# A change to a kernel

A Trainium2 kernel in raw Bass. Each change is traced through the code before it is run; then its result is given, and at the end why.

## The inputs

The reference program's inputs, by name, type and shape:

~~~text
L0_attn_x: float32 [16, 256, 128]
L0_attn_a_log: float32 [128, 16]
L0_attn_b: float32 [128, 16]
L0_attn_c: float32 [128, 16]
L0_attn_dt_w: float32 [128, 128]
L0_attn_dt_b: float32 [128]
L0_attn_conv_w: float32 [128, 1, 3]
L0_attn_conv_b: float32 [128]
L0_ffn_ln_g: float32 [128]
L0_ffn_ln_b: float32 [128]
L0_ffn_Wq: float32 [128, 1024]
L0_ffn_Wk: float32 [128, 1024]
L0_ffn_Wv: float32 [128, 1024]
L0_ffn_q_scale: float32 [16, 1, 64]
L0_ffn_k_scale: float32 [16, 1, 64]
L0_ffn_Wo: float32 [1024, 128]
L0_ffn_gate_w: float32 [128, 8]
L0_ffn_gate_b: float32 [8]
L0_ffn_w1: float32 [8, 128, 512]
L0_ffn_b1: float32 [8, 512]
L0_ffn_w2: float32 [8, 512, 128]
L0_ffn_b2: float32 [8, 128]
~~~

## The kernel

This version passes the check below. Parts that the changes do not touch are left out, as marked.

~~~python
from contextlib import ExitStack
import numpy as np
import concourse.bass as bass
from concourse import mybir
from concourse.alu_op_type import AluOpType as ALU
F32 = mybir.dt.float32
F16 = mybir.dt.float16
BF16 = mybir.dt.bfloat16
ACT = mybir.ActivationFunctionType
AX = mybir.AxisListType
NSEQ, SEQ, D = 16, 256, 128
P = 128
T = SEQ // P
H, DH = 16, 64
HD = H * DH
NE, FF = 8, 512
FC = FF // P
DS = 16
# ... lines 19 to 22 left out
NJ = 4 * T
NT = 5 * T
WS = 64.0
LN_EPS, L2_EPS = 1e-5, 1e-12
QK_SCALE = 10.0
DT_MIN, DT_MAX = 0.001, 0.1
# ... lines 29 to 31 left out
KN = 4
# ... lines 33 to 35 left out
def build(nc, x, a_log, b, c, dt_w, dt_b, conv_w, conv_b, ln_g, ln_b, Wq, Wk, Wv, q_scale, k_scale,
          Wo, gate_w, gate_b, w1, b1, w2, b2, out):
    ctx = ExitStack()
    with ctx:
# ... lines 40 to 48 left out
        wh = sb("wh", [P, 3 * HD], F16)
        wl = sb("wl", [P, 3 * HD], F16)
        w1h = sb("w1h", [P, NE * FF], F16)
        w1l = sb("w1l", [P, NE * FF], F16)
# ... lines 53 to 56 left out
        dtwT = sb("dtwT", [P, D])
        b1r = sb("b1r", [NE * FC, P])
        b1c = sb("b1c", [P, NE * FC])
        cols = sb("cols", [P, 8])
# ... lines 61 to 76 left out
        xin = sb("xin", [P, T, D])
        xn = sb("xn", [P, T, D])
        z = sb("z", [P, T, D])
# ... lines 80 to 91 left out
        raw = sb("raw", [P, NJ, 512])
        sq = sb("sq", [P, 2, 512])
        ssq = sb("ssq", [P, NJ * 8])
        nve = sb("nve", [P, NJ * 8])
        nln = sb("nln", [P, NJ * 8])
        ny = sb("ny", [P, NJ * 8])
        nu = sb("nu", [P, NJ * 8])
        nw = sb("nw", [P, NJ * 8])
        nr = sb("nr", [P, NJ * 8])
        Qs = sb("Qs", [P, T, H // 2, 4, DH], F16)
        Kh = sb("Kh", [P, T, H, 2, DH], F16)
        Kl = sb("Kl", [P, T, HD], F16)
        QT = sb("QT", [P, H, SEQ], F16)
        KT = sb("KT", [P, H, SEQ], F16)
        KL = sb("KL", [P, H // 2, SEQ], F16)
        Vh = sb("Vh", [P, T, HD], F16)
        Vl = sb("Vl", [P, T, HD], F16)
# ... lines 109 to 115 left out
        On = sb("On", [P, 2, T, GH * DH])
        OT = sb("OT", [P, HD // P, SEQ])
# ... lines 118 to 125 left out
        z2 = sb("z2", [P, T, D])
# ... lines 127 to 136 left out
        hid = sb("hid", [P, 2, FC, SEQ])
        acc = sb("acc", [P, T, D])
        aexp = sb("aexp", [P, DS, SEQ])
# ... lines 140 to 153 left out
        er = sb("er", [P, T])
        e1 = sb("e1", [P, T, D])
        e2 = sb("e2", [P, T, D])
        xy = sb("xy", [P, T, D])
        fin = sb("fin", [P, T, D])
# ... lines 159 to 166 stand in the diff
        sum_b = bank[4:6]
        misc_b = bank[6:8]
        names = """d_small d_w d_w1 d_w2 d_wo d_rows x_loaded xres_loaded fin_free
            const_pool const_vec w_high w_low w1_high w1_low setup_tr setup_vec setup_act
            g_vec g_act g_tr
            qk_ready qk_raw qk_sq qk_sum qc_done q_norm q_hi q_lo n_vec n_act k_norm k_hi k_lo
# ... lines 173 to 179 left out
        S = {n: sem(n) for n in names}
        (d_small, d_w, d_w1, d_w2, d_wo, d_rows, x_loaded, xres_loaded, fin_free,
         const_pool, const_vec, w_high, w_low, w1_high, w1_low, setup_tr, setup_vec, setup_act,
         g_vec, g_act, g_tr,
         qk_ready, qk_raw, qk_sq, qk_sum, qc_done, q_norm, q_hi, q_lo, n_vec, n_act, k_norm, k_hi, k_lo,
# ... lines 185 to 199 left out
        def bodies(eng, prologue, body, tail):
            prologue()
            body(0, older=False, old=False, new=True, newer=True)
            body(1, older=False, old=True, new=True, newer=True)
            with eng.Fori(2, NSEQ - 2) as i:
                body(i, older=True, old=True, new=True, newer=True)
            body(NSEQ - 2, older=True, old=True, new=True, newer=False)
            body(LAST, older=True, old=True, new=False, newer=False)
            tail()
        def from_one(eng, semaphore, value):
            if not isinstance(value, int) or value > 0:
                eng.wait_ge(semaphore, value)
        def pt_copied(s, h):
            on_act = sum(n in PT_ACT for n in range(h + 1))
# ... lines 214 to 219 stand in the diff
            def load_x(s):
                if not isinstance(s, int) or s > 0:
                    sp.wait_ge(g_vec, (s - 1) * KG + 10)
                sp.dma_start(xin[:, :, :], tiles(x[s])).then_inc(x_loaded, 16)
            def load_xres(s):
                if not isinstance(s, int) or s > 0:
                    sp.wait_ge(xb_done, s)
                sp.dma_start(xres[:, :, :], tiles(x[s])).then_inc(xres_loaded, 16)
# ... lines 228 to 237 stand in the diff
                for n, src in enumerate((ln_g, ln_b, dt_b, conv_b)):
                    sp.dma_start(cols[:, n:n + 1], src.unsqueeze(1)).then_inc(d_small, 16)
                sp.dma_start(cols[:, 4:7], conv_w.rearrange("p a k -> p (a k)")).then_inc(d_small, 16)
                sp.dma_start(grow[:, :], ln_g.partition_broadcast(P)).then_inc(d_small, 16)
                sp.dma_start(brow[:, :], ln_b.partition_broadcast(P)).then_inc(d_small, 16)
                sp.dma_start(gbrow[:, :], gate_b.partition_broadcast(P)).then_inc(d_small, 16)
                sp.dma_start(crow[:, :], q_scale.rearrange("h a d -> (h a d)").partition_broadcast(P)
# ... lines 245 to 260 stand in the diff
                    store_out(i - 2)
            def tail():
                store_out(LAST - 1)
                store_out(LAST)
                sp.wait_ge(fin_free, 16 * (NSEQ + 1))
            bodies(sp, prologue, body, tail)
        @block.tensor
        def _(pe):
            mm, tr = nc.tensor.matmul, nc.tensor.transpose
            def turn(s):
                pe.wait_ge(g_vec, s * KG + 20)
                for t in range(T):
                    tr(misc_b[0][:, t * P:(t + 1) * P], xn[:, t, :], ident[:, :])
                for t in range(T):
                    last = tr(misc_b[0][:, SEQ + t * P:SEQ + (t + 1) * P], z[:, t, :], ident[:, :])
                last.then_inc(g_tr, 1)
            def split(dst, s, t, w0, ready):
                hi, lo = hTh[:, t * P:(t + 1) * P], hTl[:, t * P:(t + 1) * P]
                mm(dst, hi, wh[:, w0:w0 + 512], start=True, stop=False)
                mm(dst, lo, wh[:, w0:w0 + 512], start=False, stop=False)
                mm(dst, hi, wl[:, w0:w0 + 512], start=False, stop=True).then_inc(ready, 1)
            def project(s, j):
                if j == 0:
                    pe.wait_ge(g_vec, (s + 1) * KG)
                if j >= 2:
                    pe.wait_ge(qk_raw, s * NJ + j - 1)
                t, w = divmod(j, 4)
                split(misc_b[j % 2][:, :], s, t, w * 512, qk_ready)
            def project_v(s, j):
                if j == 0:
                    pe.wait_ge(qk_raw, (s + 1) * NJ)
                    from_one(pe, o_vec, (s - 1) * KO)
                if j >= 2:
                    pe.wait_ge(v_lo, s * 2 * T + j - 1)
                t, w = divmod(j, 2)
                split(misc_b[j % 2][:, :], s, t, 2 * HD + w * 512, v_ready)
            def turn_qk(s, n):
                if n < 4:
                    pe.wait_ge(k_hi, s * 2 * T + n + 1)
                elif n < 8:
                    pe.wait_ge(q_lo, s * 2 * T + n - 3)
                else:
                    pe.wait_ge(k_lo, s * 2 * T + 2 * (n - 7))
                if n >= 2:
                    pe.wait_ge(t_done, s * NT + n - 1)
                dst = turn_b[n % 2][:, :].bitcast(F16)
                for m in range(8):
                    if n < 8:
                        t, h = (n % 4) // 2, (n % 2) * 8 + m
                    if 4 <= n < 8:
                        src = Qs[:, t, h // 2, 2 * (h % 2):2 * (h % 2) + 2, :].rearrange("p a d -> p (a d)")
                    elif n < 4:
                        src = Kh[:, t, h, :, :].rearrange("p a d -> p (a d)")
                    else:
                        src = Kl[:, n - 8, m * P:(m + 1) * P]
                    last = tr(dst[:, m * P:(m + 1) * P], src, ident16[:, :])
                last.then_inc(t_ready, 1)
            def scores(s, h, before):
                if h == 0:
                    pe.wait_ge(t_done, (s + 1) * NT)
                if h < 2 and before:
                    pe.wait_ge(gelu_done, (s - 1) * NE * FC - 2 * (1 - h))
                if h >= 2:
                    pe.wait_ge(ex_done, s * 2 * H + 2 * (h - 1))
                o, p0 = score_b[h % 2], DH * (h % 2)
                for t in range(T):
# ... lines 327 to 330 left out
                    mm(dst, q[p0:p0 + DH, :], KL[p0:p0 + DH, h // 2, 0:keys], start=False, stop=False)
                    last = mm(dst[:, t * P:keys], identb[:, :], maskb[:, :], start=False, stop=True)
                last.then_inc(sc_ready, 1)
            def turn_p(s, h):
                pe.wait_ge(p_lo, s * H + h + 1)
                dst = turn_b[h % 2][:, :].bitcast(F16)
                for n, src in enumerate((Ph, Pl)):
# ... lines 338 to 341 left out
            def weigh(s, h, before):
# ... lines 343 to 353 left out
                for t in range(T):
                    dst = sum_b[g % 2][:, (t * GH + h % GH) * DH:(t * GH + h % GH + 1) * DH]
                    terms = [(a, kb) for kb in range(t + 1) for a in ((0, Vh), (0, Vl), (1, Vh))]
                    for n, ((half, v), kb) in enumerate(terms):
                        last = mm(dst, PT[:, h % 2, half, t + kb, :], v[:, kb, h * DH:(h + 1) * DH],
# ... lines 359 to 367 left out
            def output(s, part, before=True):
                o0, o1 = misc_b
                if part < T:
                    t = part
# ... lines 372 to 375 left out
                    for m in range(HD // P):
                        last = mm(sum_b[1][:, t * P:(t + 1) * P], OT[:, m, t * P:(t + 1) * P],
                                  wos[:, m, :], start=(m == 0), stop=(m == HD // P - 1))
                    if t == T - 1:
                        last.then_inc(wo_ready, 1)
                elif part == 2:
# ... lines 382 to 386 left out
                elif part == 3:
# ... lines 388 to 392 left out
                elif part == 4:
# ... lines 394 to 403 left out
            def expert_up(s, e):
                if e == 0:
                    pe.wait_ge(o_vec, s * KO + 13)
                for q in (2 * e, 2 * e + 1):
                    if q >= 2:
                        pe.wait_ge(gelu_done, s * NE * FC + 2 * (q - 1))
                    for m in range(2):
                        f = (2 * q + m) * P
                        dst = score_b[q % 2][:, m * SEQ:(m + 1) * SEQ]
                        mm(dst, w1h[:, f:f + P], h2h[:, :], start=True, stop=False)
                        mm(dst, w1h[:, f:f + P], h2l[:, :], start=False, stop=False)
                        last = mm(dst, w1l[:, f:f + P], h2h[:, :], start=False, stop=True)
                    last.then_inc(w1_ready, 1)
            def expert_down(s, e):
                pe.wait_ge(gelu_done, s * NE * FC + FC * (e + 1))
                if e >= 2:
                    pe.wait_ge(acc_done, s * NE * T + T * (e - 1))
                for t in range(T):
                    for m in range(FC):
                        last = mm(sum_b[e % 2][:, t * P:(t + 1) * P], hid[:, e % 2, m, t * P:(t + 1) * P],
                                  w2s[:, e * FC + m, :], start=(m == 0), stop=(m == FC - 1))
                    last.then_inc(w2_ready, 1)
            def step_sizes(s):
                pe.wait_ge(c_vec, s * KC + 3)
                pe.wait_ge(v_lo, (s + 1) * 2 * T)
                mm(misc_b[1][:, 0:SEQ], dtwT[:, :], xf[:, :], start=True, stop=True).then_inc(dt_ready, 1)
# ... lines 430 to 435 left out
            def heads(i, k, old, older):
                if 1 <= k < H:
                    scores(i, k, older)
                if 5 <= k < H + 5:
                    weigh(i, k - 5, older)
                if 3 <= k < H + 3:
                    turn_p(i, k - 3)
                if k in (10, 14, 18):
                    turn_o(i, (k - 10) // GH)
                if k == 21:
# ... lines 446 to 468 stand in the diff
                for k in range(H + 1):
                    heads(i, k, old, older)
                    if old and k in (1, 2):
                        output(i - 1, k - 1, older)
                    if old and k == 4:
                        turn_y(i - 1)
                    if old and k == 7:
                        output(i - 1, 2)
                    if new and 2 <= k < 2 + NJ:
# ... lines 478 to 480 left out
                    if old and k == 10:
                        if new:
                            pe.wait_ge(qk_raw, (i + 2) * NJ - 1)
                        output(i - 1, 3)
                    if old and k == 14:
                        if new:
                            pe.wait_ge(qk_raw, (i + 2) * NJ)
# ... lines 488 to 490 left out
                    if old and k == 15:
# ... lines 492 to 495 left out
                if old:
                    pe.wait_ge(ex_done, (i + 1) * 2 * H)
                for m in range(NE + 2):
                    for k in (H + 1 + 2 * m, H + 2 + 2 * m):
                        heads(i, k, old, older)
                        if old and k % 2 == 1 and m < NE:
# ... lines 502 to 507 stand in the diff
                        expert_down(i - 1, m - 1)
                    if new and m == 3:
                        project_v(i + 1, 2)
                        project_v(i + 1, 3)
                    if new and 2 <= m < 7:
                        turn_qk(i + 1, 2 * m - 4)
                        turn_qk(i + 1, 2 * m - 3)
                    if new and m == 6:
                        if newer:
                            pe.wait_ge(v_lo, (i + 2) * 2 * T)
                            turn(i + 2)
                        step_sizes(i + 1)
            def tail():
# ... lines 521 to 523 left out
                for part in range(2, 4):
                    output(LAST, part)
# ... lines 526 to 534 left out
        def _(act):
            fn = nc.scalar.activation
# ... lines 537 to 540 left out
            def inverse_root(semaphore, at, src, ln, dst, eps):
                fn(ln, src, ACT.Ln, bias=eps).then_inc(semaphore, 1)
                act.wait_ge(semaphore, at + 1)
                fn(dst, ln, ACT.Exp, scale=-0.5).then_inc(semaphore, 1)
            def norm(s, n):
                act.wait_ge(g_vec, s * KG + (4, 14)[n])
                inverse_root(g_act, s * KGA + 2 * n, gmv[:, :, 1], gln[:, :], gy[:, :], eps_ln[:, :])
            def copy_raw(s, j):
                act.wait_ge(qk_ready, s * NJ + j + 1)
                fn(raw[:, j, :], misc_b[j % 2][:, :], ACT.Copy).then_inc(qk_raw, 1)
            def norm_qk(s):
                act.wait_ge(qk_sum, (s + 1) * NJ)
                inverse_root(n_act, s * 2, ssq[:, :], nln[:, :], ny[:, :], eps_l2[:, :])
            def v_high(s, j):
                t, w = divmod(j, 2)
                act.wait_ge(v_ready, s * 2 * T + j + 1)
                if j == 0:
                    from_one(act, pv_done, s * H)
                fn(Vh[:, t, w * 512:(w + 1) * 512], misc_b[j % 2][:, :], ACT.Copy,
                   scale=1.0 / WS).then_inc(v_hi, 1)
            def copy_turned(s, n):
                act.wait_ge(t_ready, s * NT + n + 1)
                dst, src = turned(n)
                fn(dst, src, ACT.Copy).then_inc(t_done, 1)
            def k_high(s, n):
                t, w = divmod(n, 2)
                act.wait_ge(k_norm, s * 2 * T + n + 1)
# ... lines 568 to 573 stand in the diff
            def copy_output(s):
                act.wait_ge(wo_ready, s + 1)
                fn(z2[:, :, :].rearrange("p t d -> p (t d)"), sum_b[1][:, 0:SEQ], ACT.Copy).then_inc(wo_copied, 1)
            def gate_exps(s):
                act.wait_ge(o_vec, s * KO + 17)
                for t in range(T):
                    fn(ge[:, t, :], gl[:, t, :], ACT.Exp, accum_out=gs[:, t:t + 1]).then_inc(o_act, 1)
            def exps(s, h):
                act.wait_ge(mx_done, (s * H + h + 1) * T)
                if h < 3:
                    from_one(act, p_lo, s * H)
                else:
                    act.wait_ge(p_lo, s * H + h - 2)
                for t in range(T):
                    keys = (t + 1) * P
                    fn(P32[:, h % 3, t * P:t * P + keys], score_b[h % 2][:, t * P:t * P + keys], ACT.Exp,
                       bias=mx[:, h % 2, t:t + 1],
                       accum_out=rs[:, h // GH, t, h % GH:h % GH + 1]).then_inc(ex_done, 1)
            def copy_pt(s, h):
                act.wait_ge(pt_ready, s * H + h + 1)
                from_one(act, pv_done, s * H + h - 1)
                fn(PT[:, h % 2, :, :, :].rearrange("p a b q -> p (a b q)"),
                   turn_b[h % 2][:, :].bitcast(F16)[:, 0:6 * P], ACT.Copy).then_inc(pt_act, 1)
            def copy_ot(s, g):
                act.wait_ge(ot_ready, s * NG + g + 1)
                if g == 0:
                    from_one(act, wo_ready, s)
                fn(OT[:, 2 * g:2 * g + 2, :].rearrange("p m q -> p (m q)"), sum_b[g % 2][:, :],
                   ACT.Copy).then_inc(ot_done, 1)
            def decay(s, d):
                if d == 0:
                    act.wait_ge(c_vec, s * KC + 5)
                fn(aexp[:, d, :], dt[:, :], ACT.Exp, scale=negA[:, d:d + 1]).then_inc(a_done, 1)
            def step_tanh(s):
                act.wait_ge(dt_ready, s + 1)
                fn(th[:, :], misc_b[1][:, 0:SEQ], ACT.Tanh, bias=half_dtb[:, :], scale=0.5
                   ).then_inc(tanh_done, 1)
            def gelus(s, e):
                for q in (2 * e, 2 * e + 1):
# ... lines 613 to 615 left out
                    for m in range(2):
                        f = 2 * q + m
                        fn(hid[:, e % 2, f % FC, :], score_b[q % 2][:, m * SEQ:(m + 1) * SEQ],
                           ACT.Gelu_apprx_tanh, bias=b1c[:, f:f + 1], scale=1.0 / WS).then_inc(gelu_done, 1)
            def last_norm(s):
                act.wait_ge(e_vec, s * KE + 4)
                inverse_root(e_act, s * 2, emv[:, :, 1], eln[:, :], ey[:, :], eps_ln[:, :])
            def prologue():
                with_exp_and_ln()
# ... lines 625 to 653 stand in the diff
            def heads(i, k):
                if k - 4 in PT_ACT:
                    copy_pt(i, k - 4)
                if k in (11, 15, 19):
                    copy_ot(i, (k - 11) // GH)
                if k == 21:
                    copy_ot(i, NG - 1)
            def body(i, older, old, new, newer):
                for k in range(H + 1):
# ... lines 663 to 665 left out
                    if new and 3 <= k < 3 + NJ:
                        copy_raw(i + 1, k - 3)
                    heads(i, k)
                    if old and k == 3:
# ... lines 670 to 672 left out
                    if newer and k == 3:
                        norm(i + 2, 0)
                    if old and k == 4:
                        root_o(i - 1)
                    if newer and k == 10:
                        norm(i + 2, 1)
                    if old and k == 12:
                        gate_exps(i - 1)
                    if new and k == 12:
# ... lines 682 to 687 stand in the diff
                    if new and 1 <= m < 3:
                        k_high(i + 1, 2 * m - 2)
                        k_high(i + 1, 2 * m - 1)
                    if new and 3 <= m < 8:
                        copy_turned(i + 1, 2 * m - 6)
                        copy_turned(i + 1, 2 * m - 5)
                    for k in (H + 1 + 2 * m, H + 2 + 2 * m):
                        heads(i, k)
                    if old and m < NE:
# ... lines 697 to 707 left out
                    gelus(LAST, e)
                with_exp_and_ln()
                last_norm(LAST)
            bodies(act, prologue, body, tail)
# ... lines 712 to 721 stand in the diff
                nc.gpsimd.tensor_tensor(raw[:, 4 * t + w, :], raw[:, 4 * t + w, :],
                                        crow[:, w * 512:(w + 1) * 512], ALU.mult).then_inc(qc_done, 1)
            def q_low(s, n):
                t, w = divmod(n, 2)
                pool.wait_ge(q_hi, s * 2 * T + n + 1)
                pair = Qs[:, t, 4 * w:4 * w + 4, :, :]
# ... lines 728 to 753 stand in the diff
                                        ).then_inc(p_lo, 1)
            def x_bias(s):
                pool.wait_ge(xres_loaded, 16 * (s + 1))
                from_one(pool, xy_done, s)
                nc.gpsimd.tensor_tensor(xb[:, :, :], xres[:, :, :],
                                        brow[:, :].unsqueeze(1).broadcast_to([P, T, D]), ALU.add
                                        ).then_inc(xb_done, 1)
            def prologue():
# ... lines 762 to 765 left out
                                        base=0, pattern=[[-1, P]], channel_multiplier=1
                                        ).then_inc(const_pool, 1)
                nc.gpsimd.affine_select(out=mask[:, :], in_=mask[:, :], compare_op=ALU.is_ge, fill=MASKED,
                                        base=0, pattern=[[-1, P]], channel_multiplier=1
# ... lines 770 to 788 stand in the diff
                        x_bias(i - 1)
                    if new and 4 <= k < 4 + NJ:
                        square(i + 1, k - 4)
                    if 2 <= k:
                        p_low(i, k - 2)
                if new:
                    for n in range(2 * T):
                        k_unit(i + 1, n)
                    for n in range(2 * T):
                        q_scaled(i + 1, n)
# ... lines 799 to 802 left out
                    for n in range(2 * T):
                        k_low(i + 1, n)
# ... lines 805 to 808 left out
        def _(dve):
            V = nc.vector
            def root_step(n, semaphore, done, root_ready, ve, y0, a, b_, dst, src, eps):
                if n == 0:
                    dve.wait_ge(semaphore, done)
                    V.tensor_scalar(ve, src, eps, None, ALU.add).then_inc(semaphore, 1)
                    dve.wait_ge(*root_ready)
                    dve.wait_ge(semaphore, done + 1)
                    V.scalar_tensor_tensor(a, y0, -0.5, ve, ALU.mult, ALU.mult).then_inc(semaphore, 1)
                elif n == 1:
                    dve.wait_ge(semaphore, done + 2)
                    V.tensor_tensor(b_, a, y0, ALU.mult).then_inc(semaphore, 1)
                else:
                    dve.wait_ge(semaphore, done + 3)
                    V.scalar_tensor_tensor(dst, b_, 1.5, y0, ALU.add, ALU.mult).then_inc(semaphore, 1)
# ... lines 824 to 826 left out
            def aggregate(semaphore, done, st6, mv):
                dve.wait_ge(semaphore, done)
# ... lines 829 to 831 left out
            def normalise(semaphore, done, dst, src, mv, r):
                dve.wait_ge(semaphore, done)
                for t in range(T):
                    V.tensor_scalar(dst[:, t, :], src(t), mv[:, t, 0:1], r[:, t:t + 1],
                                    ALU.subtract, ALU.mult).then_inc(semaphore, 1)
            def g_step(s, n):
                at = s * KG
                if n < 12:
                    src = (lambda t: xin[:, t, :]) if n < 6 else (lambda t: xn[:, t, :])
                    at += 10 * (n // 6)
                if n in (0, 6):
                    if n == 0:
                        dve.wait_ge(x_loaded, 16 * (s + 1))
                    else:
                        dve.wait_ge(g_vec, at)
                    stats(g_vec, src, gst)
                elif n in (1, 7):
                    aggregate(g_vec, at + 2, gst, gmv)
                elif n in (2, 3, 4, 8, 9, 10):
                    root_step(n % 6 - 2, g_vec, at + 4, (g_act, s * KGA + 2 + 2 * (n // 6)), gve[:, :],
                              gy[:, :], gu[:, :], gw[:, :], gr[:, :], gmv[:, :, 1], LN_EPS)
                elif n in (5, 11):
                    normalise(g_vec, at + 8, (xn, z)[n // 6], src, gmv, gr)
                elif n == 12:
                    dve.wait_ge(g_tr, s + 1)
                    V.tensor_copy(xnT[:, 1:SEQ + 1], misc_b[0][:, 0:SEQ]).then_inc(g_vec, 1)
                    V.tensor_scalar(hT[:, :], misc_b[0][:, SEQ:2 * SEQ], lng, lnb, ALU.mult, ALU.add
                                    ).then_inc(g_vec, 1)
                elif n == 13:
                    dve.wait_ge(g_vec, at + 22)
                    V.tensor_copy(hTh[:, :], hT[:, :]).then_inc(g_vec, 1)
                else:
                    dve.wait_ge(g_vec, at + 23)
                    V.tensor_tensor(hTl[:, :], hT[:, :], hTh[:, :], ALU.subtract).then_inc(g_vec, 1)
            def qk_sums(s, j):
                dve.wait_ge(qk_sq, s * NJ + j + 1)
                V.tensor_reduce(ssq[:, j * 8:(j + 1) * 8], sq[:, j % 2, :].rearrange("p (h d) -> p h d", d=DH),
                                AX.X, ALU.add).then_inc(qk_sum, 1)
            def q_high(s, n):
                t, w = divmod(n, 2)
                dve.wait_ge(q_norm, s * 2 * T + n + 1)
                V.tensor_copy(Qs[:, t, 4 * w:4 * w + 4, 0:4:3, :],
                              raw[:, 4 * t + w, :].rearrange("p (a h d) -> p a h d", h=2, d=DH)).then_inc(q_hi, 1)
            def norm_step(s, n):
                if n == 0:
                    dve.wait_ge(qk_sum, (s + 1) * NJ)
                from_zero = s * KN
                if n == 0:
                    V.tensor_scalar(nve[:, :], ssq[:, :], L2_EPS * WS * WS, None, ALU.add).then_inc(n_vec, 1)
                    dve.wait_ge(n_act, s * 2 + 2)
                    dve.wait_ge(n_vec, from_zero + 1)
                    V.scalar_tensor_tensor(nu[:, :], ny[:, :], -0.5, nve[:, :], ALU.mult, ALU.mult
                                           ).then_inc(n_vec, 1)
                elif n == 1:
                    dve.wait_ge(n_vec, from_zero + 2)
                    V.tensor_tensor(nw[:, :], nu[:, :], ny[:, :], ALU.mult).then_inc(n_vec, 1)
                else:
                    dve.wait_ge(n_vec, from_zero + 3)
                    V.scalar_tensor_tensor(nr[:, :], nw[:, :], 1.5, ny[:, :], ALU.add, ALU.mult
                                           ).then_inc(n_vec, 1)
# ... lines 892 to 897 left out
            def maxima(s, h):
                dve.wait_ge(sc_ready, s * H + h + 1)
# ... lines 900 to 902 left out
            def p_high(s, h):
                dve.wait_ge(ex_done, s * 2 * H + 2 * h + 2)
                from_one(dve, pt_ready, s * H + h - 1)
                V.tensor_copy(Ph[:, h % 2, :], P32[:, h % 3, :]).then_inc(p_hi, 1)
            def copy_pt(s, h):
                dve.wait_ge(pt_ready, s * H + h + 1)
# ... lines 909 to 911 left out
            def inverse_sums(s, g):
                dve.wait_ge(ex_done, s * 2 * H + 2 * GH * (g + 1))
                V.reciprocal(rr[:, g % 2, :], rs[:, g, :, :].rearrange("p t h -> p (t h)")).then_inc(rr_done, 1)
            def divide(s, g):
                dve.wait_ge(rr_done, s * NG + g + 1)
                dve.wait_ge(pv_done, s * H + GH * (g + 1))
# ... lines 918 to 921 left out
            def o_step(s, n):
# ... lines 923 to 942 left out
                elif n == 8:
                    dve.wait_ge(o_vec, at + 12)
                    V.tensor_tensor(h2l[:, :], h2T[:, :], h2h[:, :], ALU.subtract).then_inc(o_vec, 1)
# ... lines 946 to 961 left out
                elif n == 13:
                    dve.wait_ge(o_vec, at + 18)
                    for t in range(T):
                        V.tensor_scalar(gate[:, t, 0:NE], ge[:, t, :], grs[:, t:t + 1], None, ALU.mult
# ... lines 966 to 973 left out
            def add_expert(s, e, t):
# ... lines 975 to 980 left out
                V.scalar_tensor_tensor(acc[:, t, :], sum_b[e % 2][:, t * P:(t + 1) * P],
                                       gate[:, t, e:e + 1], acc[:, t, :], ALU.mult, ALU.add
                                       ).then_inc(acc_done, 1)
            def convolve(s, n):
                if n == 0:
                    V.tensor_scalar(cv[:, 0, :], xnT[:, 1:SEQ + 1], cols[:, 5:6], cb, ALU.mult, ALU.add
                                    ).then_inc(c_vec, 1)
                else:
                    dve.wait_ge(c_vec, s * KC + n)
                    V.scalar_tensor_tensor((cv[:, 1, :], xf[:, :])[n - 1], xnT[:, 2 * n - 2:2 * n - 2 + SEQ],
                                           cols[:, 2 * n + 2:2 * n + 3], cv[:, n - 1, :], ALU.mult, ALU.add
                                           ).then_inc(c_vec, 1)
            def step_inputs(s, n):
                if n == 0:
                    dve.wait_ge(tanh_done, s + 1)
                    half = 0.5 * (DT_MAX - DT_MIN)
                    V.tensor_scalar(dt[:, :], th[:, :], half, half + DT_MIN, ALU.mult, ALU.add
                                    ).then_inc(c_vec, 1)
                else:
                    dve.wait_ge(c_vec, s * KC + 4)
                    V.tensor_tensor(u[:, :], dt[:, :], xf[:, :], ALU.mult).then_inc(c_vec, 1)
            def scan(s, d):
# ... lines 1003 to 1005 left out
                from_one(dve, y_done, s * DS + d - 1)
                V.tensor_tensor_scan(st[:, d % 2, :], aexp[:, d, :], u[:, :], 0.0, ALU.mult, ALU.add
                                     ).then_inc(scan_done, 1)
            def add_state(s, d):
                dve.wait_ge(scan_done, s * DS + d + 1)
                if d == 0:
                    V.tensor_scalar(y[:, :], st[:, 0, :], bc[:, 0:1], None, ALU.mult).then_inc(y_done, 1)
                else:
                    dve.wait_ge(y_done, s * DS + d)
                    V.scalar_tensor_tensor(y[:, :], st[:, d % 2, :], bc[:, d:d + 1], y[:, :],
                                           ALU.mult, ALU.add).then_inc(y_done, 1)
            def e_step(s, n):
# ... lines 1018 to 1028 left out
                elif n == 6:
                    dve.wait_ge(e_vec, at + 10)
                    V.tensor_tensor(e2[:, :, :], e1[:, :, :],
                                    grow[:, :].unsqueeze(1).broadcast_to([P, T, D]), ALU.mult
# ... lines 1033 to 1038 left out
            def add_y(s):
                dve.wait_ge(xb_done, s + 1)
                dve.wait_ge(y_tr, s + 1)
                from_one(dve, e_vec, s * KE)
                V.tensor_tensor(xy[:, :, :].rearrange("p t d -> p (t d)"), sum_b[1][:, 0:SEQ],
                                xb[:, :, :].rearrange("p t d -> p (t d)"), ALU.add).then_inc(xy_done, 1)
            def prologue():
                V.memset(pad[:, :], 0.0).then_inc(fin_free, 16)
                V.memset(eps_ln[:, :], LN_EPS)
                V.memset(eps_l2[:, :], L2_EPS * WS * WS)
                V.memset(xnT[:, :], 0.0)
                V.memset(gate[:, :, :].rearrange("p t e -> p (t e)"), 0.0)
                dve.wait_ge(const_pool, 4)
                V.tensor_copy(ident16[:, :], ident[:, :]).then_inc(const_vec, 1)
                V.tensor_copy(identb[:, :], ident[:, :]).then_inc(const_vec, 1)
# ... lines 1054 to 1074 stand in the diff
                dve.wait_ge(setup_vec, 3)
                V.tensor_scalar(negA[:, :], spt[:, 3, :], -1.0, None, ALU.mult).then_inc(setup_vec, 1)
# ... lines 1077 to 1095 stand in the diff
            O_AT = {(4, 1): 0, (4, 2): 1, (6, 0): 2, (6, 1): 3, (6, 2): 4, (7, 0): 5, (8, 0): 6, (8, 2): 7,
                    (10, 0): 8, (11, 0): 9, (11, 1): 10, (11, 2): 11, (13, 0): 12, (13, 2): 13, (15, 0): 14,
                    (16, 1): 15}
            N_AT = {(14, 0): 0, (14, 1): 1, (14, 2): 2}
            def body(i, older, old, new, newer):
                def between(k, place):
                    if older and (k, place) in E_AT:
                        e_step(i - 2, E_AT[k, place])
                    if newer and (k, place) in G_AT:
                        g_step(i + 2, G_AT[k, place])
                    if old and (k, place) in O_AT:
# ... lines 1107 to 1109 left out
                for k in range(H + 1):
# ... lines 1111 to 1115 left out
                    if old and k == 6:
# ... lines 1117 to 1122 left out
                    if new and 0 <= j < NJ:
# ... lines 1124 to 1128 left out
                for m in range(NE + 2):
                    if m == 0:
                        p_high(i, H - 1)
                        inverse_sums(i, 2)
                        divide(i, 2)
                        copy_pt(i, H - 3)
                        copy_pt(i, H - 2)
                        inverse_sums(i, 3)
                    if old and m >= 2:
                        add_expert(i - 1, m - 2, 0)
                    if m == 1:
                        copy_pt(i, H - 1)
                    if new and m in (2, 3):
                        q_high(i + 1, 2 * m - 4)
                        q_high(i + 1, 2 * m - 3)
                    if m < NE:
                        scan(i, 2 * m)
                    if old and m >= 2:
                        add_expert(i - 1, m - 2, 1)
                    if m < NE:
                        scan(i, 2 * m + 1)
# ... lines 1150 to 1155 stand in the diff
                    if new and m in (2, 3, 4):
                        convolve(i + 1, m - 2)
                    if newer and m == 7:
                        g_step(i + 2, 12)
                    if m < NE:
                        add_state(i, 2 * m + 1)
                    if newer and m == 7:
                        g_step(i + 2, 13)
                        g_step(i + 2, 14)
# ... lines 1165 to 1183 left out
_FFN = ['ln_g', 'ln_b', 'Wq', 'Wk', 'Wv', 'q_scale', 'k_scale', 'Wo', 'gate_w', 'gate_b', 'w1', 'b1', 'w2', 'b2']
# ... lines 1185 to 1198 left out
~~~

## The check

Each version is built for the chip and then run in the instruction-level simulator with its race detector on. The run must end, and the outputs must be finite and agree with the reference within bounds. A version can fail by a data race, a semaphore race, a deadlock, NaN or inf, wrong values, a read of memory that it has not written, or a refusal by the build. The simulator fills memory that was never written with NaN and refuses most reads of bytes that still belong to an earlier tile.

## Change 1, to the kernel above

~~~diff
--- before.py
+++ after.py
@@ -159,8 +159,9 @@
         xres = sb("xres", [P, T, D])
         xb = sb("xb", [P, T, D])
         krow = sq[:, :, :].rearrange("p a n -> p (a n)")
+        W1COLS = NE // 2 * FF
         W32 = raw[:, 0:6, :].rearrange("p a n -> p (a n)")
-        W132 = aexp[:, :, :].rearrange("p a n -> p (a n)")
+        W132 = hid[:, :, :, :].rearrange("p r c n -> p (r c n)")
         bank = [ctx.enter_context(nc.psum_tensor(f"bank{n}", [P, 512], F32)) for n in range(8)]
         score_b = bank[0:2]
         turn_b = bank[2:4]
@@ -214,6 +215,23 @@
             if h in PT_ACT:
                 return pt_act, s * len(PT_ACT) + on_act
             return pt_dve, s * (H - len(PT_ACT)) + h + 1 - on_act
+        def square_on(eng, ops, s, j):
+            eng.wait_ge(qk_raw, s * NJ + j + 1)
+            from_one(eng, qk_sum, s * NJ + j - 1)
+            ops.tensor_tensor(sq[:, j % 2, :], raw[:, j, :], raw[:, j, :], ALU.mult).then_inc(qk_sq, 1)
+        def over_norm_on(eng, ops, s, n, part, done):
+            t, w = divmod(n, 2)
+            eng.wait_ge(n_vec, (s + 1) * KN)
+            c0 = (2 * t + part) * H + w * 8
+            group = raw[:, 4 * t + 2 * part + w, :].rearrange("p (h d) -> p h d", d=DH)
+            ops.tensor_tensor(group, group, nr[:, c0:c0 + 8].unsqueeze(2).broadcast_to([P, 8, DH]), ALU.mult
+                              ).then_inc(done, 1)
+        def k_low_on(eng, ops, s, n):
+            t, w = divmod(n, 2)
+            eng.wait_ge(k_hi, s * 2 * T + n + 1)
+            ops.tensor_tensor(Kl[:, t, w * 512:(w + 1) * 512].rearrange("p (h d) -> p h d", d=DH),
+                              raw[:, 4 * t + 2 + w, :].rearrange("p (h d) -> p h d", d=DH),
+                              Kh[:, t, w * 8:(w + 1) * 8, 0, :], ALU.subtract).then_inc(k_lo, 1)
         block = ctx.enter_context(nc.Block())
         @block.sync
         def _(sp):
@@ -228,10 +246,17 @@
             def store_out(s):
                 sp.wait_ge(e_vec, (s + 1) * KE)
                 sp.dma_start(tiles(out[s]), fin[:, :, :]).then_inc(fin_free, 16)
+            def load_w1(half):
+                if half == 1:
+                    sp.wait_ge(w1_low, 1)
+                e0 = half * NE // 2
+                sp.dma_start(W132.rearrange("p (e f) -> p e f", e=NE // 2),
+                             w1[e0:e0 + NE // 2].rearrange("e p f -> p e f")).then_inc(d_w1, 16)
             def prologue():
                 load_x(0)
                 for n, w in enumerate((Wq, Wk, Wv)):
                     sp.dma_start(W32[:, n * HD:(n + 1) * HD], w).then_inc(d_w, 16)
+                load_x(1)
                 for dst, src in ((dtw, dt_w), (b1r, b1.rearrange("e (c p) -> (e c) p", p=P)),
                                  (al, a_log), (bs, b), (cs, c), (gws, gate_w), (b2s, b2)):
                     sp.dma_start(dst[:, :], src).then_inc(d_small, 16)
@@ -245,16 +270,16 @@
                               ).then_inc(d_small, 16)
                 sp.dma_start(krow, k_scale.rearrange("h a d -> (h a d)").partition_broadcast(P)
                               ).then_inc(d_small, 16)
-                sp.dma_start(W132.rearrange("p (e f) -> p e f", e=NE),
-                             w1.rearrange("e p f -> p e f")).then_inc(d_w1, 16)
                 sp.dma_start(w2s[:, :, :].rearrange("p (e c) n -> p e c n", e=NE),
                              w2.rearrange("e (c p) n -> p e c n", p=P)).then_inc(d_w2, 16)
                 sp.dma_start(wos[:, :, :], Wo.rearrange("(c p) n -> p c n", p=P)).then_inc(d_wo, 16)
-                load_x(1)
                 load_xres(0)
+                load_w1(0)
             def body(i, older, old, new, newer):
                 if newer:
                     load_x(i + 2)
+                if not old:
+                    load_w1(1)
                 if old:
                     load_xres(i)
                 if older:
@@ -446,23 +471,23 @@
                     turn_o(i, NG - 1)
             def prologue():
                 pe.wait_ge(const_vec, 3)
+                turn(0)
                 pe.wait_ge(d_small, 16 * 17)
                 tr(misc_b[1][:, 0:D], dtw[:, :], ident[:, :])
                 tr(misc_b[1][:, D:D + NE * FC], b1r[:, :], ident[0:NE * FC, 0:NE * FC]).then_inc(setup_tr, 1)
-                turn(0)
                 pe.wait_ge(w_low, 1)
                 pe.wait_ge(setup_vec, 1)
                 for j in range(NJ):
                     project(0, j)
+                pe.wait_ge(w_low, 2)
                 for j in range(2 * T):
                     project_v(0, j)
-                for n in range(NT):
-                    turn_qk(0, n)
                 pe.wait_ge(v_lo, 2 * T)
                 turn(1)
                 step_sizes(0)
+                for n in range(NT):
+                    turn_qk(0, n)
                 scores(0, 0, False)
-                pe.wait_ge(w1_low, 1)
                 pe.wait_ge(d_w2, 16)
                 pe.wait_ge(d_wo, 16)
             def body(i, older, old, new, newer):
@@ -502,6 +527,8 @@
                             expert_up(i - 1, m)
                     if new and m == NE - 1:
                         scores(i + 1, 0, old)
+                    if not old and m == NE + 1:
+                        pe.wait_ge(w1_low, 2)
                     if old and 1 <= m <= NE:
                         if m <= 2:
                             pe.wait_ge(ot_done, i * NG + 2 + m)
@@ -568,6 +595,9 @@
                 fn(Kh[:, t, w * 8:(w + 1) * 8, :, :],
                    raw[:, 4 * t + 2 + w, :].rearrange("p (h d) -> p h d", d=DH).unsqueeze(2)
                    .broadcast_to([P, 8, 2, DH]), ACT.Copy).then_inc(k_hi, 1)
+            def split_w1(half):
+                act.wait_ge(d_w1, 16 * (half + 1))
+                fn(w1h[:, half * W1COLS:(half + 1) * W1COLS], W132, ACT.Copy, scale=WS).then_inc(w1_high, 1)
             def root_o(s):
                 act.wait_ge(o_vec, s * KO + 4)
                 inverse_root(o_act, s * KOA, omv[:, :, 1], oln[:, :], oy[:, :], eps_ln[:, :])
@@ -625,29 +655,28 @@
                 act.wait_ge(const_vec, 3)
                 norm(0, 0)
                 act.wait_ge(d_w, 48)
-                fn(wh[:, :], W32, ACT.Copy, scale=WS).then_inc(w_high, 1)
+                fn(wh[:, 0:2 * HD], W32[:, 0:2 * HD], ACT.Copy, scale=WS).then_inc(w_high, 1)
                 norm(0, 1)
+                fn(wh[:, 2 * HD:3 * HD], W32[:, 2 * HD:3 * HD], ACT.Copy, scale=WS).then_inc(w_high, 1)
                 act.wait_ge(d_small, 16 * 17)
                 fn(spt[:, 0, :], al[:, :], ACT.Abs).then_inc(setup_act, 1)
                 act.wait_ge(setup_act, 1)
                 fn(spt[:, 1, :], spt[:, 0, :], ACT.Exp, scale=-1.0).then_inc(setup_act, 1)
                 act.wait_ge(setup_act, 2)
                 fn(spt[:, 2, :], spt[:, 1, :], ACT.Ln, bias=1.0).then_inc(setup_act, 1)
-                act.wait_ge(w_low, 1)
+                act.wait_ge(w_low, 2)
                 for j in range(NJ):
                     copy_raw(0, j)
                 norm_qk(0)
-                act.wait_ge(d_w1, 16)
-                fn(w1h[:, :], W132, ACT.Copy, scale=WS).then_inc(w1_high, 1)
-                act.wait_ge(setup_vec, 4)
                 for j in range(2 * T):
                     v_high(0, j)
+                norm(1, 0)
+                norm(1, 1)
+                act.wait_ge(setup_vec, 4)
                 for n in range(NT):
                     if n < 2 * T:
                         k_high(0, n)
                     copy_turned(0, n)
-                norm(1, 0)
-                norm(1, 1)
                 with_gelu_and_tanh()
                 step_tanh(0)
                 with_exp_and_ln()
@@ -682,6 +711,8 @@
                         norm_qk(i + 1)
                 with_gelu_and_tanh()
                 for m in range(NE + 2):
+                    if not old and m in (2, 6):
+                        split_w1(m // 4)
                     if new and m in (2, 4):
                         v_high(i + 1, m - 2)
                         v_high(i + 1, m - 1)
@@ -712,10 +743,7 @@
         @block.gpsimd
         def _(pool):
             def square(s, j):
-                pool.wait_ge(qk_raw, s * NJ + j + 1)
-                from_one(pool, qk_sum, s * NJ + j - 1)
-                nc.gpsimd.tensor_tensor(sq[:, j % 2, :], raw[:, j, :], raw[:, j, :], ALU.mult
-                                        ).then_inc(qk_sq, 1)
+                square_on(pool, nc.gpsimd, s, j)
             def q_scaled(s, n):
                 t, w = divmod(n, 2)
                 pool.wait_ge(qk_sq, s * NJ + 4 * t + w + 1)
@@ -728,26 +756,13 @@
                 src = raw[:, 4 * t + w, :].rearrange("p (a h d) -> p a h d", h=2, d=DH)
                 nc.gpsimd.tensor_tensor(pair[:, :, 1:3, :], src, pair[:, :, 0:4:3, :], ALU.subtract
                                         ).then_inc(q_lo, 1)
-            def over_norm(s, n, part, done):
-                t, w = divmod(n, 2)
-                pool.wait_ge(n_vec, (s + 1) * KN)
-                if part == 0:
-                    pool.wait_ge(qc_done, s * 2 * T + n + 1)
-                c0 = (2 * t + part) * H + w * 8
-                group = raw[:, 4 * t + 2 * part + w, :].rearrange("p (h d) -> p h d", d=DH)
-                nc.gpsimd.tensor_tensor(group, group, nr[:, c0:c0 + 8].unsqueeze(2).broadcast_to([P, 8, DH]),
-                                        ALU.mult).then_inc(done, 1)
             def q_unit(s, n):
-                over_norm(s, n, 0, q_norm)
+                pool.wait_ge(qc_done, s * 2 * T + n + 1)
+                over_norm_on(pool, nc.gpsimd, s, n, 0, q_norm)
             def k_unit(s, n):
-                over_norm(s, n, 1, k_norm)
+                over_norm_on(pool, nc.gpsimd, s, n, 1, k_norm)
             def k_low(s, n):
-                t, w = divmod(n, 2)
-                pool.wait_ge(k_hi, s * 2 * T + n + 1)
-                nc.gpsimd.tensor_tensor(
-                    Kl[:, t, w * 512:(w + 1) * 512].rearrange("p (h d) -> p h d", d=DH),
-                    raw[:, 4 * t + 2 + w, :].rearrange("p (h d) -> p h d", d=DH),
-                    Kh[:, t, w * 8:(w + 1) * 8, 0, :], ALU.subtract).then_inc(k_lo, 1)
+                k_low_on(pool, nc.gpsimd, s, n)
             def p_low(s, h):
                 pool.wait_ge(p_hi, s * H + h + 1)
                 nc.gpsimd.tensor_tensor(Pl[:, h % 2, :], P32[:, h % 3, :], Ph[:, h % 2, :], ALU.subtract
@@ -770,19 +785,12 @@
                                         ).then_inc(const_pool, 1)
                 pool.wait_ge(d_small, 16 * 17)
                 pool.wait_ge(setup_vec, 2)
-                for j in range(NJ):
-                    square(0, j)
-                    if j % 4 == 3:
-                        q_scaled(0, 2 * (j // 4))
-                        q_scaled(0, 2 * (j // 4) + 1)
+                for n in range(2 * T):
+                    q_scaled(0, n)
                 for n in range(2 * T):
                     q_unit(0, n)
                 for n in range(2 * T):
                     q_low(0, n)
-                for n in range(2 * T):
-                    k_unit(0, n)
-                for n in range(2 * T):
-                    k_low(0, n)
             def body(i, older, old, new, newer):
                 for k in range(H + 2):
                     if old and k == 0:
@@ -1054,21 +1062,27 @@
                 V.tensor_copy(maskb[:, :], mask[:, :]).then_inc(const_vec, 1)
                 for n in range(12):
                     g_step(0, n)
-                dve.wait_ge(w_high, 1)
-                V.scalar_tensor_tensor(wl[:, :], W32, WS, wh[:, :], ALU.mult, ALU.subtract).then_inc(w_low, 1)
-                dve.wait_ge(setup_tr, 1)
-                dve.wait_ge(d_small, 16 * 17)
-                V.tensor_copy(dtwT[:, :], misc_b[1][:, 0:D])
-                V.tensor_copy(b1c[:, :], misc_b[1][:, D:D + NE * FC]).then_inc(setup_vec, 1)
+                for n, (c0, c1) in enumerate(((0, 2 * HD), (2 * HD, 3 * HD))):
+                    dve.wait_ge(w_high, n + 1)
+                    V.scalar_tensor_tensor(wl[:, c0:c1], W32[:, c0:c1], WS, wh[:, c0:c1],
+                                           ALU.mult, ALU.subtract).then_inc(w_low, 1)
+                    if n == 0:
+                        for part in range(12, 15):
+                            g_step(0, part)
+                        dve.wait_ge(setup_tr, 1)
+                        dve.wait_ge(d_small, 16 * 17)
+                        V.tensor_copy(dtwT[:, :], misc_b[1][:, 0:D])
+                        V.tensor_copy(b1c[:, :], misc_b[1][:, D:D + NE * FC]).then_inc(setup_vec, 1)
                 V.tensor_scalar(half_dtb[:, :], dtb, 0.5, None, ALU.mult)
                 V.tensor_tensor(bc[:, :], bs[:, :], cs[:, :], ALU.mult)
                 V.scalar_tensor_tensor(crow[:, :], crow[:, :], QK_SCALE, krow, ALU.mult, ALU.mult
                                        ).then_inc(setup_vec, 1)
                 dve.wait_ge(setup_vec, 2)
-                for n in range(12, 15):
-                    g_step(0, n)
                 for j in range(NJ):
+                    square_on(dve, V, 0, j)
                     qk_sums(0, j)
+                    if j < 3:
+                        convolve(0, j)
                 dve.wait_ge(setup_act, 3)
                 V.scalar_tensor_tensor(spt[:, 3, :], al[:, :], 0.0, spt[:, 2, :], ALU.max, ALU.add
                                        ).then_inc(setup_vec, 1)
@@ -1077,19 +1091,27 @@
                 for n in range(3):
                     norm_step(0, n)
                 for n in range(2 * T):
-                    q_high(0, n)
+                    over_norm_on(dve, V, 0, n, 1, k_norm)
+                for n in range(2):
+                    g_step(1, n)
                 for j in range(2 * T):
                     v_low(0, j)
-                for n in range(3):
-                    convolve(0, n)
-                for n in range(15):
+                for n in range(2, 12):
                     g_step(1, n)
-                dve.wait_ge(w1_high, 1)
-                V.scalar_tensor_tensor(w1l[:, :], W132, WS, w1h[:, :], ALU.mult, ALU.subtract
-                                       ).then_inc(w1_low, 1)
+                for n in range(2 * T):
+                    q_high(0, n)
+                for n in range(12, 15):
+                    g_step(1, n)
+                for n in range(2 * T):
+                    k_low_on(dve, V, 0, n)
                 maxima(0, 0)
                 step_inputs(0, 0)
                 step_inputs(0, 1)
+            def split_w1(half):
+                dve.wait_ge(w1_high, half + 1)
+                V.scalar_tensor_tensor(w1l[:, half * W1COLS:(half + 1) * W1COLS], W132, WS,
+                                       w1h[:, half * W1COLS:(half + 1) * W1COLS], ALU.mult, ALU.subtract
+                                       ).then_inc(w1_low, 1)
             E_AT = {(1, 0): 0, (1, 2): 1, (3, 0): 2, (3, 1): 3, (3, 2): 4, (4, 0): 5, (5, 0): 6, (5, 2): 7}
             G_AT = {(2, 0): 0, (2, 2): 1, (7, 1): 2, (7, 2): 3, (8, 1): 4, (9, 0): 5, (9, 1): 6, (9, 2): 7,
                     (12, 0): 8, (12, 1): 9, (12, 2): 10}
@@ -1150,6 +1172,8 @@
                         add_state(i, 2 * m)
                     if newer and m == 0:
                         g_step(i + 2, 11)
+                    if not old and m in (2, 6):
+                        split_w1(m // 4)
                     if new and m in (2, 4):
                         v_low(i + 1, m - 2)
                         v_low(i + 1, m - 1)
~~~

### Trace

1. Hunks in order.
- `W132` moves from `aexp` to `hid`, with `W1COLS = NE // 2 * FF`.
- New helpers `square_on`, `over_norm_on`, `k_low_on` touch `sq`, `raw`, `nr`, `Kh`, `Kl`, and increment `qk_sq`, `done`, `k_lo`.
- SP gets `load_w1(half)`; `load_x(1)` moves earlier; half 1 is loaded in `body(0)`.
- PE: `turn(0)` goes first; a `w_low` 2 wait is added; `turn(1)` and `step_sizes(0)` precede `turn_qk`; the `w1_low` wait becomes 2 at m = 9 of body 0.
- ACT: `wh` is written in two parts, `norm(1, ·)` moves earlier, `split_w1` runs at m = 2 and 6 of body 0.
- Pool: the helpers are used; first-sequence squares, k_unit and k_low leave the prologue.
- DVE: `wl` in two parts, reordered prologue, Pool's removed work added, `split_w1` at m = 2 and 6.

2. Shapes of the staging. `hid` is [P, 2, 4, 256], 2048 floats per partition. `W1COLS` = 4·512 = 2048. `e0 = half * NE // 2` gives 0 and 4. The slices of `w1h` and `w1l` are 0:2048 and 2048:4096, all of NE·FF. `hid` is allocated before the alias. Sizes agree.

3. Can the staging be overwritten early? Half 0: DMA, `d_w1` 16, ACT writes `w1h` and raises `w1_high` to 1, DVE waits for that and raises `w1_low` to 1, then SP's `sp.wait_ge(w1_low, 1)` releases half 1. Both readers of half 0 are finished by then. Half 1 takes `d_w1` to 32, issued only after 16 was seen, so no increments mix. The first gelu into `hid` is `gelus(0, ·)` in body 1. It uses the results of `expert_up(0, 0)`, which PE issues after `pe.wait_ge(w1_low, 2)` in body 0. Printed bodies order the gelu's operand by `w1_ready`; the exact wait in lines 613 to 615 is left out, but it is unchanged and the score bank needs it. The alias is closed.

4. Does splitting in body 0 close a cycle? DVE at m = 2 waits for ACT's split at m = 2. ACT before that does heads up to k = 20 and `k_high(1, 0..1)`. These need Pool's `k_unit`, which follows `p_low` of head 15, fed by `p_high(i, H - 1)` at DVE m = 0, and `copy_ot(i, 2)`, fed by `divide(i, 2)` at DVE m = 0. None needs DVE past m = 2 among the printed lines. `copy_ot(i, 3)` belongs to k = 21, after ACT's split. At m = 6 the DMA depends only on `w1_low` 1, and SP has already passed `load_x(2)` (g_vec ≥ 34, met in the prologue). PE's wait at m = 9 follows `scores(1, 0)` at m = 7. No cycle is visible. ACT's hidden decay lines are unchanged.

5. SP's early `load_x(1)`. It waits for `g_vec` 10, stopping the small loads. Do the first steps need `d_small`? `g_step(0, 0..5)` needs `x_loaded` 16, `const_pool` 4 and ACT's `norm(0, 0)`, which waits for `const_vec` 3 and `g_vec` 4. Pool's printed affine selects stand before its `d_small` wait. Counting: stats 2, aggregate 2, root 4, normalise 2, so 10 is reached, and it also proves `xin` was read. Small loads still total 7+4+1+3+1+1 = 17.

6. PE start. `turn(0)` waits for `const_vec` 3 and `g_vec` 20, and writes `misc_b[0]`; the setup transposes write `misc_b[1]`. DVE reads bank 0 in `g_step(0, 12)` while PE may write bank 1: different banks. PE then waits for `setup_vec` 1, and `project(0, 0)` for `g_vec` 24, the count after `g_step(0, 14)`. Both banks are free.

7. Is weight half 0 enough for `project`? Columns w·512 + 512 reach at most 2048 = 2·HD. `w_low` 1 follows `w_high` 1, so both pieces exist. `project_v` uses 2048:3072, after `pe.wait_ge(w_low, 2)`. `W32` aliases `raw[:, 0:6]`, so `copy_raw` must not write rows 4 and 5 while DVE reads the last third: `act.wait_ge(w_low, 2)` stands before it. DVE's path to `w_low` 2 needs `g_tr`, `setup_tr`, `d_small` and `w_high` 2. ACT raises the last one after `norm(0, 1)`, whose `g_vec` 14 comes from earlier DVE steps.

8. DVE squares. `krow` aliases `sq`: `dve.wait_ge(setup_vec, 2)` precedes the first square, so `krow` was consumed. Trip j = 0 waits for `qk_raw` 1; j = 2 waits for `qk_sum` 1, so slot 0 was reduced; j = 7 waits for `qk_sum` 6. Pool's `q_scaled` overwrites q rows only after `qk_sq` 1, 2, 5, 6. Pool's own first square needs `qk_raw` 9, from ACT after `norm_qk(0)`, which waited for `qk_sum` 8, so the `qk_sq` increments from two engines are ordered.

9. `convolve(0, j)` now runs without a wait for `xnT`. `g_step(0, 13)` already waited for `g_vec` 22, past the `xnT` copy at 21, and `cols` came with `d_small`. n = 1 and 2 wait for `c_vec`.

10. `over_norm_on(dve, V, 0, n, 1, k_norm)`: waits for `n_vec` 4, and norm_step makes 2+1+1 = 4. Rows are 2, 3, 6, 7, which Pool never touches here. The operands are SBUF at partition 0, with a legal broadcast. The `qc_done` wait moved into `q_unit`.

11. Deadlock in the reordered prologue? DVE `g_step(1, 0..1)` brings `g_vec` to 28, for `norm(1, 0)`, which sits after `v_high`. `v_low` needs `v_high`, and ACT has that after `norm_qk(0)`. Then `g_step(1, 2..11)` reaches 44, with `norm(1, 1)` at 38 ahead of `k_high` on ACT. PE's `turn(1)` needs `v_lo` 4 and 44; both are met. `q_high` needs Pool's `q_unit`, which needs `qc_done` and `n_vec` 4. `g_step(1, 12)` needs `g_tr` 2, now raised before any `turn_qk`. `k_low_on` n = 3 needs `k_high(0, 3)`, after `copy_turned(0, 2)`, after `turn_qk(0, 2)`; PE gets there after `step_sizes(0)` with `c_vec` 3. `turn_qk(0, 9)` needs `k_lo` 4. The chain ends.

12. Overwrites by sequence 1. `xn` and `z` were read by `turn(0)`, proved by `g_tr` 1. `hTh` and `hTl` were read by `project_v(0)`; `g_tr` 2 comes from later transposes, and the Trainium skill's TensorE page says matmuls complete in program order. `misc_b[0]` is rewritten by `turn(1)` only after `v_lo` 4. `misc_b[1]`, written by `step_sizes(0)`, is read by ACT's tanh before its first `exps`. PE's `scores(0, 3)` waits for `ex_done`, and it precedes `project(1, 1)` in body 0.

13. `raw` in body 0: `copy_raw(1, 0)` follows `project(1, 0)`, which PE issues after `turn_qk(0, 7)` waited for `q_lo` 4 and `turn_qk(0, 9)` for `k_lo` 4. DVE's and Pool's readers are done. Pool's first `k_lo` needs `k_hi` 5, after `t_ready` 10, hence after DVE's four increments. Its first `k_norm` needs `n_vec` 8, later than DVE's four.

14. Operand rules: DVE writes f16 `Kl` from f32 and f16 SBUF, all at partition 0. ACT's Copy inside the gelu set is safe: the ScalarE page puts copy in every set.

15. Weighing: no fault was found. The riskiest new access is the first gelu over `hid` while it still stages `w1`. `pe.wait_ge(w1_low, 2)` at m = 9 of body 0 closes it. The remaining doubt lies in left-out lines. The forecast is a pass.

Verdict before the run: it passes the check (chance of passing: 88 in 100).

### Result

The version failed with a data race.

~~~text
RaceCondition: Single-core race (core 0)
READ(cols) without proper synchronization with prior op WRITE(cols) that updates d_small to 128, but this READ only waited on d_small >= 0. The prior op is SDMA packets on HWDGE queue of SP (qSPDynamicHW) engines 0,1,2,3,4,5,6,7,8,9,10,11,12,13,14,15 (#12 on engine 0).
Prior Instruction I-65 :  SP DMACopy out=[dt.float32@cols_set:[[8, 128], [1, 1]]] in=[dt.float32@in_L0_ffn_ln_g_set:[[1, 128], [1, 1]]] queue=qSPDynamicHW mode=Copy oob_is_err=True cce_op=AluOpType.bypass single_packet=False ant_dge_precooked=True  update:S[d_small]+=16
Current Instruction I-6438 : DVE TensorScalarPtr out=[dt.float32@hT_set:[[256, 128], [1, 256]]] in=[dt.float32@bank6_set+256:[[512, 128], [1, 256]], dt.float32@cols_set:[[8, 128], [1, 1]], dt.float32@cols_set+1:[[8, 128], [1, 1]]] op0=AluOpType.mult reverse0=False op1=AluOpType.add reverse1=False apply_transpose=False is_tensor_scalar_addr=False is_scalar_tensor_tensor=False is_tensor_tensor_scan=False negate_second_output=False  update:S[g_vec]++1
~~~

## Trying a fix

The READ is the `hT` instruction of `g_step(0, 12)` on DVE: its scalars `cols` and `cols` + 1 are `lng` and `lnb`. The prior WRITE is the `ln_g` load. Seven small loads precede it, so it is the eighth and takes `d_small` to 16 · 8 = 128; the `ln_b` load makes 144. DVE had waited on no `d_small` count. Before the change, `dve.wait_ge(d_small, 16 * 17)` preceded the three steps; now the loop over `part` runs before it. The waits for `x_loaded` and `g_tr` do not cover these loads. A repair that waits on `d_small` must supply the full 272 before `g_step(0, 12)`, since the loads share one semaphore and a smaller count proves no particular one landed. Moving the wait above the loop covers both columns. The other printed prologue readers of small loads, on PE, ACT and Pool, follow their own waits.

~~~diff
--- before.py
+++ after.py
@@ -1068,8 +1068,8 @@
                                            ALU.mult, ALU.subtract).then_inc(w_low, 1)
                     if n == 0:
+                        dve.wait_ge(d_small, 16 * 17)
                         for part in range(12, 15):
                             g_step(0, part)
                         dve.wait_ge(setup_tr, 1)
-                        dve.wait_ge(d_small, 16 * 17)
                         V.tensor_copy(dtwT[:, :], misc_b[1][:, 0:D])
                         V.tensor_copy(b1c[:, :], misc_b[1][:, D:D + NE * FC]).then_inc(setup_vec, 1)
~~~

DVE now sees all 17 small loads before it reads `lng` and `lnb`, and every later wait keeps its count. The moved wait cannot close a cycle: SP needs only `g_vec` 10 for `load_x(1)` before those loads, and DVE has raised 20 by then. No space or increment changes. The risk is a second fault hidden by this early stop, in the reordered prologue or the split of `w1`; recounting the printed waits shows none. Chance of passing: 87 in 100.

The patched version passed the check.

The run confirms that waiting for all 17 loads ahead of parts 12 to 14 ends the race and that the wait closes no cycle in the simulator; the patched version was not run on a chip. It cures the fault. It gives up only the overlap of those three parts with the small loads; `project(0, 0)` needed `setup_vec` 1, hence `d_small` 272, anyway. No other printed place needs mending.

## Why change 1 failed

The deciding rule is in the DMA page of the Trainium skill: only the full completion count shows that the data landed. Before the change, `g_step(0, 12)` stood after both `dve.wait_ge(d_small, 16 * 17)` and `dve.wait_ge(setup_vec, 2)`. A chip could read an unloaded `cols` and scale `hT` wrongly; whether it does depends on timing (not run).

The trace in hindsight. Step 6 went wrong. It followed `g_step(0, 12)` only for PSUM banks, closed with "Both banks are free", and never asked who writes `lng` and `lnb`. Step 5 asked "Do the first steps need `d_small`?" but answered it for parts 0 to 5 alone; its count of 17 loads does not say where DVE waits for them. Step 9 came closest: it says "`cols` came with `d_small`", which is true for `convolve`, after the wait, yet not for part 12.

The diff shows the moved loop above `dve.wait_ge(d_small, 16 * 17)`, and `g_step` names `lng, lnb`. Their definitions are left out, but the names could still be questioned: SP loads `ln_g` and `ln_b` into `cols` with `d_small`, and `turn(0)` is printed ahead of PE's `d_small` wait.

Step 7 counted `d_small` among what DVE needs on its path to `w_low` 2, but did not notice that this wait came after the read.

Step 15 named the gelu over `hid` as the riskiest new access and placed the remaining doubt in left-out lines, but the missing order shows in the printed lines.

To carry over. When a change moves a step above a DMA wait on the same engine, list every operand of that step, the per-partition scalars included, and find for each DMA-loaded one a wait for its full count that still precedes the step, on the same engine or on another engine whose later signal the step waits for.
